# A change to a kernel

A Trainium2 kernel in Tile. Each change is traced through the code before it is run; then its result is given, and at the end why.

## The kernel

This version passes the check below. Parts that the changes do not touch are left out, as marked.

~~~python
import math
from contextlib import ExitStack
import numpy as np
import concourse.bass as bass
import concourse.tile as tile
from concourse import bass_utils, mybir
F32 = mybir.dt.float32
U8 = mybir.dt.uint8
AF = mybir.ActivationFunctionType
ALU = mybir.AluOpType
AX = mybir.AxisListType
PSUM = bass.MemoryType.PSUM
B, S, D = 16, 100, 128
NT = B * S
G4 = 4 * S
NG = B // 4
CK = 1444
CD = 96
CA = CD + 1
NCH = 12
CKP = NCH * 128
NH = 16
BIG = 1e30
MARK = -3e38
LAMBDA_INIT = 0.8 - 0.6 * math.exp(-0.3)
def _pack(parts, axis):
    at, n = {}, 0
    for name, a in parts:
        at[name] = (n, a.shape[axis])
        n += a.shape[axis]
    return np.ascontiguousarray(np.concatenate([a for _, a in parts], axis=axis)), at
def _layout(i):
    f = np.float32
    arr = {}
    row = lambda name: i[name].reshape(1, -1)
    col = lambda v: np.ascontiguousarray(v.reshape(-1, 128).T)
    ctx = i["ctx_768"]
    arr["ctxT"] = np.concatenate([ctx.transpose(0, 2, 1), np.ones((B, 1, CK), f)], axis=1)
    cn = np.zeros((B, CKP, CA), f)
    cn[:, :CK, :CD] = ctx
    cn[:, :CK, CD] = 1.0
# ... lines 42 to 47 stand in the diff
        ("l0_bo", row("L0_attn_b_out")), ("l0x_bo", row("L0_xattn_bo")), ("l0_bg", row("L0_ffn_gate_b")),
        ("l1_eb", row("L1_ffn_expert_bias")), ("l1_sb2", row("L1_ffn_sb2")),
        ("l2_sub", row("L2_attn_subln_w")),
        ("l2_lq1", row("L2_attn_lq1")), ("l2_lk1", row("L2_attn_lk1")),
        ("l2_lq2", row("L2_attn_lq2")), ("l2_lk2", row("L2_attn_lk2")),
        ("l2x_bo", row("L2_xattn_bo")), ("l2_b2", i["L2_ffn_b2"][0:1]),
        ("l2_gamma", row("L2_ffn_gamma")), ("l2_beta", row("L2_ffn_beta")),
        ("l3_bq", row("L3_attn_bq")), ("l3_bk", row("L3_attn_bk")), ("l3_bv", row("L3_attn_bv")),
        ("l3_bo", row("L3_attn_bo")), ("l3x_b2", row("L3_xattn_b2")),
        ("l3x_go", row("L3_xattn_g_norm_out")), ("l3x_bo", row("L3_xattn_b_norm_out")),
        ("l3_bg", row("L3_ffn_bg")), ("mg", i["L3_xattn_mod_gate"].reshape(1, 1)),
    ]
    arr["rowv"], rat = _pack(rows, 1)
    cols = [
        ("l0_g", col(i["L0_attn_ln_g"])), ("l0_b", col(i["L0_attn_ln_b"])),
        ("l0_bqk", col(i["L0_attn_b_qkv"][:256])),
        ("l1_b1", np.concatenate([col(i["L1_ffn_b1"]), col(i["L1_ffn_sb1"])], axis=1)),
        ("l1_b3", np.concatenate([col(i["L1_ffn_b3"]), col(i["L1_ffn_sb3"])], axis=1)),
        ("l2_bng", col(i["L2_attn_bn_gamma"])), ("l2_bnb", col(i["L2_attn_bn_beta"])),
        ("l2_b1", col(i["L2_ffn_b1"][0])),
        ("fi", col(i["L3_xattn_b_film_in"])), ("fo", col(i["L3_xattn_b_film_out"])),
        ("g_in", col(i["L3_xattn_g_norm_in"])), ("b_in", col(i["L3_xattn_b_norm_in"])),
        ("g_ffn", col(i["L3_xattn_g_ffn"])), ("b_ffn", col(i["L3_xattn_b_ffn"])),
        ("l3x_b1", col(i["L3_xattn_b1"])),
        ("log_dt", col(i["L3_xattn_log_dt"])), ("D", col(i["L3_xattn_D_skip"])),
        ("A_re", i["L3_xattn_A_re"]), ("A_im", i["L3_xattn_A_im"]),
        ("C_re", i["L3_xattn_C_re"]), ("C_im", i["L3_xattn_C_im"]),
    ]
    arr["colv"], cat = _pack(cols, 1)
    p, q = np.arange(128)[:, None], np.arange(128)[None, :]
    tri = np.where(p >= q, 0.0, -BIG)[:, :S]
    tri3 = np.where(p >= q, 5.0, -10000.0)[:, :S]
# ... lines 80 to 86 stand in the diff
    arr["cst"], kat = _pack([(n, np.asarray(a, f)) for n, a in consts], 1)
    wts = [
        ("l0_qkv", np.concatenate([i["L0_attn_w_qkv"], i["L0_attn_w_ent"]]).T), ("l0_out", i["L0_attn_w_out"].T),
        ("l0_gw", i["L0_ffn_gate_w"]),
        ("l1_qkv", i["L1_attn_w_attn"].T), ("l1_out", i["L1_attn_w_proj"].T), ("l1_gw", i["L1_ffn_gate_w"].T),
        ("l2_qk", np.concatenate([i["L2_attn_" + n] for n in ("q1_w", "q2_w", "k1_w", "k2_w")]).T),
        ("l2_v", i["L2_attn_v_w"].T),
        ("l2_c", i["L2_attn_c_w"].T.reshape(2, 128, 128).transpose(1, 0, 2).reshape(128, 256)),
        ("l2_w1", i["L2_ffn_w1"][0]),
        ("l2_w2", i["L2_ffn_w2"][0].reshape(4, 128, 128).transpose(1, 0, 2).reshape(128, 512)),
        ("l3_qkv", np.concatenate([i["L3_attn_Wq"], i["L3_attn_Wk"], i["L3_attn_Wv"]]).T),
        ("l3_out", i["L3_attn_Wo"].T),
        ("l3x_fi", i["L3_xattn_W_film_in"]), ("l3x_fo", i["L3_xattn_W_film_out"]),
        ("l3x_w1", i["L3_xattn_W1"]),
        ("l3x_w2", i["L3_xattn_W2"].reshape(4, 128, 128).transpose(1, 0, 2).reshape(128, 512)),
        ("l3_gw", i["L3_ffn_wg"].T),
    ]
    arr["wts"], wat = _pack(wts, 1)
    def heads(w, nh):
        d = w.shape[0] // nh
        return w.reshape(nh, d, w.shape[1]).transpose(1, 0, 2)
    def cross(tag, wqT, wk, wv, nh, bq, wo):
        d = wqT.shape[0] // nh
        parts = [("q", heads(wqT, nh).reshape(d, -1)), ("k", heads(wk.T, nh).reshape(d, -1))]
        if bq is not None:
            parts.append(("bq", np.ascontiguousarray(bq.reshape(nh, d).T)))
        if wo is not None:
            parts += [("v", heads(wv.T, nh).reshape(d, -1)), ("o", heads(wo, nh).reshape(d, -1))]
        arr[tag], at = _pack(parts, 1)
        return at
    z = lambda n: np.zeros((1, n), f)
    up = lambda w, b: np.concatenate([w, b.reshape(1, -1)])
# ... lines 119 to 123 left out
    arr["l1x_v"] = up(i["L1_xattn_Wv"].T, i["L1_xattn_bv"])
    qa, qb = np.zeros((128, 2, 4, 32), f), np.zeros((128, 2, 1), f)
    ka, va = np.zeros((CA, 2, 4, 32), f), np.zeros((CA, 2, 4, 32), f)
    hm, so = np.zeros((4, 32, 4), f), np.zeros((4, 32, 4, NH, 9), f)
    uk, uv = up(i["L2_xattn_wk"], i["L2_xattn_bk"]), up(i["L2_xattn_wv"], i["L2_xattn_bv"])
    for r in range(4):
        for a in range(4):
# ... lines 131 to 137 left out
            so[r, o + np.arange(9), a, h, np.arange(9)] = 1.0
    arr["l2x"], xat["l2x"] = _pack([
        ("q", qa.reshape(128, 256)), ("bq", qb.reshape(128, 2)), ("hm", hm.reshape(128, 4)),
        ("so", so.reshape(128, 576)), ("wo", i["L2_xattn_wo"])], 1)
    arr["l2xk"], xat["l2xk"] = _pack([("k", ka.reshape(CA, 256)), ("v", va.reshape(CA, 256))], 1)
    xat["l3x"] = cross("l3x", i["L3_xattn_Wq"].T, up(i["L3_xattn_Wk"], z(128)), None, 4, None, None)
    arr["l3x_v"] = i["L3_xattn_Wv"]
    def moe(wa, wb, wc):
        t = [w.transpose(1, 0, 2).reshape(128, -1) for w in (wa, wb)]
        t.append(wc.reshape(8, 4, 128, 128).transpose(2, 0, 1, 3).reshape(128, -1))
        return np.concatenate(t, axis=1)
    arr["l0f"] = moe(i["L0_ffn_w1"], i["L0_ffn_w3"], i["L0_ffn_w2"])
    arr["l3f"] = moe(i["L3_ffn_Wgate"].transpose(0, 2, 1), i["L3_ffn_Wup"].transpose(0, 2, 1),
                     i["L3_ffn_Wdown"].transpose(0, 2, 1))
    l1 = [np.concatenate([i["L1_ffn_" + a].reshape(1024, 128), i["L1_ffn_s" + a]]).T for a in ("w1", "w3")]
    w2 = np.concatenate([i["L1_ffn_w2"].transpose(0, 2, 1).reshape(1024, 128), i["L1_ffn_sw2"].T])
    l1.append(w2.reshape(9, 128, 128).transpose(1, 0, 2).reshape(128, -1))
    arr["l1f"] = np.concatenate(l1, axis=1)
    arr["l1_b2"] = i["L1_ffn_b2"]
    return {k: np.ascontiguousarray(v) for k, v in arr.items()}, rat, cat, kat, wat, xat
class Decoder:
    def __init__(self, tc, ctx, ins, at, out):
        self.tc, self.nc, self.ins, self.out = tc, tc.nc, ins, out
        self.rat, self.cat, self.kat, self.wat, self.xat = at
        nc = self.nc
        cp = self.cp = ctx.enter_context(tc.tile_pool(name="const", bufs=1))
        self.fw = ctx.enter_context(tc.tile_pool(name="fw", bufs=1))
        self.X = cp.tile([S, B, D], F32, name="X")
        nc.sync.dma_start(out=self.X, in_=ins["x"])
        def load(name, rows=128, eng=None):
            n = ins[name].shape[-1]
            t = cp.tile([rows, n], F32, name=f"{name}_sb")
            (eng or nc.sync).dma_start(out=t, in_=ins[name])
# ... lines 171 to 173 left out
        nr = ins["rowv"].shape[-1]
        self.rowv = cp.tile([S, nr], F32, name="rowv_sb")
        nc.scalar.dma_start(out=self.rowv, in_=ins["rowv"].to_broadcast([S, nr]))
        self.wts = load("wts")
        self.l1_b2 = load("l1_b2", 16)
        self.l1x_v = load("l1x_v", CA)
        self.l3x_v = load("l3x_v", CD)
        tm = cp.tile([S, B], U8, name="tm8")
        nc.scalar.dma_start(out=tm, in_=ins["tmask"])
        self.tm = cp.tile([S, B], F32, name="tm")
        nc.vector.tensor_copy(self.tm, tm)
        self.ident = self.k("ident")
# ... lines 186 to 193 left out
    def k(self, n):
        a, w = self.kat[n]
        return self.cst[:, a : a + w]
# ... lines 197 to 202 left out
    def w(self, n, lo=0, width=None):
        a, w = self.wat[n]
        return self.wts[:, a + lo : a + (w if width is None else lo + width)]
    def copy(self, out, in_):
        self.flip ^= 1
        if self.flip:
            self.nc.vector.tensor_copy(out, in_)
        else:
            self.nc.scalar.copy(out, in_)
    def ln(self, pool, src, dst, eps):
        nc = self.nc
        st = pool.tile([S, B, 6], F32, tag="ln_st", name="ln_st")
# ... lines 215 to 219 left out
        nc.scalar.activation(sd, mv[:, :, 1], AF.Sqrt, bias=self.eps[eps][:S])
        rs = pool.tile([S, B], F32, tag="ln_rs", name="ln_rs")
        nc.vector.reciprocal(rs, sd)
        for b in range(B):
            eng = nc.gpsimd if b % 2 else nc.vector
            eng.tensor_scalar(dst[:, b, :], src[:, b, :], mv[:, b, 0:1], rs[:, b : b + 1], ALU.subtract, ALU.mult)
    def turn(self, psp, src, dst, scale=None, bias=None):
        nc = self.nc
        for g in range(NG):
            ps = psp.tile([128, 512], F32, tag="ps", name="ps_turn")
            for j in range(4):
                nc.tensor.transpose(ps[:, j * S : (j + 1) * S], src[:, 4 * g + j, :], self.ident[:S, :S])
            o = dst[:, g * G4 : (g + 1) * G4]
            if scale is None:
                self.copy(o, ps[:, :G4])
            else:
                nc.vector.tensor_scalar(o, ps[:, :G4], scale, bias, ALU.mult, ALU.add)
    def add_rows(self, dst, row):
        self.nc.gpsimd.tensor_tensor(dst, dst, row.unsqueeze(1).to_broadcast([S, B, D]), ALU.add)
    def attn_scores(self, b, wp, psS, qT, kT, mask, mode):
# ... lines 240 to 269 left out
        nc.scalar.activation(
            sc.rearrange("p h k -> p (h k)"), sc.rearrange("p h k -> p (h k)"), AF.Exp,
            scale=(1.0 / 1.5 if mode == "clip" else 1.0),
        )
        return sc
    def attn_pv(self, wp, psT, psO, sc, va, dv):
        nc = self.nc
        pt = wp.tile([S, NH, S], F32, tag="pt", name="pt")
        for g in range(4):
            ps = psT.tile([128, 512], F32, tag="ps", name="ps_pt")
# ... lines 280 to 286 left out
        rs = wp.tile([S, NH], F32, tag="rs", name="rs")
# ... lines 288 to 292 left out
        ps = psT.tile([128, 512], F32, tag="ps", name="ps_ot")
# ... lines 294 to 305 left out
            ps = psp.tile([128, 512], F32, tag="ps", name="ps_proj")
# ... lines 307 to 314 left out
    def attn_pools(self, st):
        tc = self.tc
        wp = st.enter_context(tc.tile_pool(name="wp", bufs=2))
        w1 = st.enter_context(tc.tile_pool(name="w1", bufs=1))
        psS = st.enter_context(tc.tile_pool(name="psS", bufs=2, space=PSUM))
        psT = st.enter_context(tc.tile_pool(name="psT", bufs=2, space=PSUM))
        psO = st.enter_context(tc.tile_pool(name="psO", bufs=2, space=PSUM))
        return wp, w1, psS, psT, psO
    def l0_attn(self):
        nc = self.nc
        with ExitStack() as st:
            wp, w1, psS, psT, psO = self.attn_pools(st)
# ... lines 327 to 355 left out
    def attn_loop(self, wp, psS, psT, psO, qT, kT, mask, mode, va, wo, scale):
        nc = self.nc
        nxt = self.attn_scores(0, wp, psS, qT, kT, mask, mode)
        for b in range(B):
# ... lines 360 to 362 left out
            pv, rs = self.attn_pv(wp, psT, psO, sc, va[:, b], 8)
# ... lines 364 to 369 left out
        nc.vector.tensor_reduce(s, src, AX.X, ALU.add, apply_absolute_value=True)
        ones = w1.tile([128, 128], F32, tag="ones", name="ones")
        nc.vector.memset(ones, 1.0)
        ps = psO.tile([128, 512], F32, tag="po", name="ps_q")
# ... lines 374 to 385 left out
    def l1_attn(self):
        nc = self.nc
        with ExitStack() as st:
            wp, w1, psS, psT, psO = self.attn_pools(st)
# ... lines 390 to 399 left out
            for b in range(B):
# ... lines 401 to 403 left out
                self.copy(va[:, b, :, 0:8], ps[:S, :128].rearrange("p (h e) -> p h e", h=NH))
            self.attn_loop(wp, psS, psT, psO, qT, kT, self.k("tri")[:S], "add", va, wo, 1.0)
    def l2_attn(self):
        nc = self.nc
        with ExitStack() as st:
            wp, w1, psS, psT, psO = self.attn_pools(st)
            self.ln(w1, self.X, self.XN, 1e-5)
            self.turn(psT, self.XN, self.XT)
            XT = self.XT
            bst = w1.tile([128, NG, 6], F32, name="bst")
            for g in range(NG):
# ... lines 415 to 418 left out
            nc.scalar.activation(bsd, bmv[:, 1:2], AF.Sqrt, bias=self.eps[1e-5])
# ... lines 420 to 422 left out
            for g in range(NG):
                v = XT[:, g * G4 : (g + 1) * G4]
                nc.vector.tensor_scalar(v, v, bmv[:, 0:1], brs, ALU.subtract, ALU.mult)
                nc.gpsimd.tensor_scalar(v, v, self.c("l2_bnb"), None, ALU.add)
            t = []
            for j in range(4):
                d = w1.tile([128, NT], F32, name=f"qk{j}")
                self.project(psT, self.w("l2_qk", 128 * j, 128), XT, d, None, 1.0 / math.sqrt(8.0) if j < 2 else 1.0)
                t.append(d)
            va = w1.tile([S, B, NH, 17], F32, name="va")
            nc.gpsimd.memset(va[:, :, :, 16:17], 1.0)
            for b in range(B):
# ... lines 435 to 437 left out
                self.copy(va[:, b, :, 0:16], ps[:S, :256].rearrange("p (h e) -> p h e", h=NH))
            e = []
            for j in (1, 2):
                pr = w1.tile([S, 8], F32, name=f"lp{j}")
                nc.vector.tensor_tensor(pr, self.r(f"l2_lq{j}"), self.r(f"l2_lk{j}"), ALU.mult)
                sm = w1.tile([S, 1], F32, name=f"ls{j}")
                nc.vector.tensor_reduce(sm, pr, AX.X, ALU.add)
                nc.scalar.activation(sm, sm, AF.Exp)
                e.append(sm)
            nlam = w1.tile([S, 1], F32, name="nlam")
            nc.vector.tensor_tensor(nlam, e[1], e[0], ALU.subtract)
# ... lines 449 to 451 left out
            def scores(u):
                b, j = divmod(u, 2)
                return self.attn_scores(b, wp, psS, t[j], t[2 + j], None, "none")
            nxt = scores(0)
            for u in range(2 * B):
                b, j = divmod(u, 2)
                sc = nxt
                if u + 1 < 2 * B:
                    nxt = scores(u + 1)
                pv, rs = self.attn_pv(wp, psT, psO, sc, va[:, b], 16)
                if j == 0:
                    y1 = wp.tile([S, NH, 16], F32, tag="y1", name="y1")
                    nc.vector.tensor_tensor(y1, pv[:, :, 0:16], rs.unsqueeze(2).to_broadcast([S, NH, 16]), ALU.mult)
                    continue
                y = Y[:, b]
                nc.vector.tensor_scalar(rs, rs, nlam, None, ALU.mult)
                y2 = wp.tile([S, NH, 16], F32, tag="y2", name="y2")
                nc.vector.tensor_tensor(y2, pv[:, :, 0:16], rs.unsqueeze(2).to_broadcast([S, NH, 16]), ALU.mult)
# ... lines 470 to 473 left out
            nc.scalar.activation(ss, ss, AF.Sqrt, bias=self.eps[1e-5][:S], scale=1.0 / 16.0)
# ... lines 475 to 478 left out
            for b in range(B):
# ... lines 480 to 482 left out
                self.attn_out(b, wp, psT, psO, o.rearrange("p h e -> p (h e)"), self.w("l2_c"), 1.0)
    def l3_attn(self):
        nc = self.nc
        with ExitStack() as st:
            wp, w1, psS, psT, psO = self.attn_pools(st)
            self.ln(w1, self.X, self.XN, 1e-5)
            self.turn(psT, self.XN, self.XT)
# ... lines 490 to 492 left out
            qk = [w1.tile([S, B, NH, 8], F32, name=f"tm{j}") for j in range(2)]
# ... lines 494 to 497 left out
            for b in range(B):
# ... lines 499 to 501 left out
                for j, bias in enumerate(("l3_bq", "l3_bk", "l3_bv")):
                    d = va[:, b, :, 0:8] if j == 2 else qk[j][:, b]
                    nc.vector.tensor_tensor(d, v3(ps[:S, 128 * j : 128 * j + 128]), v3(self.r(bias)), ALU.add)
                for j in range(2):
                    sq = wp.tile([S, NH, 8], F32, tag="sq", name="sq")
                    nc.gpsimd.tensor_tensor(sq, qk[j][:, b], qk[j][:, b], ALU.mult)
                    nc.vector.tensor_reduce(ss[j][:, b, :], sq, AX.X, ALU.add)
            qkT = []
            for j in range(2):
# ... lines 511 to 516 left out
                for b in range(B):
                    nc.gpsimd.tensor_tensor(
                        qk[j][:, b], qk[j][:, b], rn[:, b, :].unsqueeze(2).to_broadcast([S, NH, 8]), ALU.mult
                    )
                d = w1.tile([128, NT], F32, name=f"qkT{j}")
                self.turn(psT, qk[j].rearrange("p b h e -> p b (h e)"), d)
                qkT.append(d)
            self.attn_loop(wp, psS, psT, psO, qkT[0], qkT[1], self.k("tri3")[:S], "clip", va, self.w("l3_out"), 0.5)
    def xattn_weights(self, tag, nh, d, scale, xw, psA):
        nc, at = self.nc, self.xat[tag]
        raw = self.fw.tile([128, 12288], F32, tag="big", name=f"{tag}_raw")
        n = self.ins[tag].shape[-1]
        nc.sync.dma_start(out=raw[:d, :n], in_=self.ins[tag])
        v = {}
        for key, (a, w) in at.items():
            v[key] = raw[:d, a : a + w].rearrange("p (h e) -> p h e", h=nh)
        wqk = xw.tile([128, nh, CA], F32, name=f"{tag}_wqk")
        for h0 in range(0, nh, 5):
            m = min(5, nh - h0)
            ps = psA.tile([128, 512], F32, tag="ps", name="ps_w")
            for j in range(m):
                nc.tensor.matmul(ps[:, j * CA : (j + 1) * CA], lhsT=v["q"][:, h0 + j, :], rhs=v["k"][:, h0 + j, :],
                                 start=True, stop=True)
            nc.scalar.mul(wqk[:, h0 : h0 + m, :].rearrange("p h e -> p (h e)"), ps[:, : m * CA], scale)
        cq = xw.tile([CA, nh], F32, name=f"{tag}_cq")
        if "bq" in v:
            ps = psA.tile([128, 512], F32, tag="ps", name="ps_w")
            for h in range(nh):
                nc.tensor.matmul(ps[:CA, h : h + 1], lhsT=v["k"][:, h, :], rhs=v["bq"][:, h, :], start=True, stop=True)
            nc.vector.tensor_scalar(cq, ps[:CA, :nh], scale, None, ALU.mult)
        else:
            nc.vector.memset(cq, 0.0)
        if "o" not in v:
            return wqk, cq, None
        wvo = xw.tile([CA, nh, D], F32, name=f"{tag}_wvo")
        for h0 in range(0, nh, 4):
            m = min(4, nh - h0)
            ps = psA.tile([128, 512], F32, tag="ps", name="ps_w")
            for j in range(m):
                nc.tensor.matmul(ps[:CA, j * D : (j + 1) * D], lhsT=v["v"][:, h0 + j, :], rhs=v["o"][:, h0 + j, :],
# ... lines 557 to 565 stand in the diff
            for j in range(m):
                nc.tensor.matmul(ps[:CA, j * S : (j + 1) * S], lhsT=wqk[:, h0 + j, :],
                                 rhs=self.XT[:, b * S : (b + 1) * S], start=True, stop=True)
            nc.vector.tensor_tensor(
                qk[:, h0 : h0 + m, :], ps[:CA, : m * S].rearrange("p (h q) -> p h q", h=m),
                cq[:, h0 : h0 + m].unsqueeze(2).to_broadcast([CA, m, S]), ALU.add,
            )
        return qk
    def xattn(self, tag, nh, d, scale, bo, taps=False):
        nc, tc, ins = self.nc, self.tc, self.ins
        with ExitStack() as st:
            xw = st.enter_context(tc.tile_pool(name="xw", bufs=1))
            wp = st.enter_context(tc.tile_pool(name="wp", bufs=2))
            cx = st.enter_context(tc.tile_pool(name="cx", bufs=2))
            psS = st.enter_context(tc.tile_pool(name="psS", bufs=2, space=PSUM))
            psA = st.enter_context(tc.tile_pool(name="psA", bufs=2, space=PSUM))
            s4 = self.s4d_pools(st) if taps else None
            wqk, cq, wvo = self.xattn_weights(tag, nh, d, scale, xw, psA)
            if wvo is None:
                wvo = self.l1x_v.unsqueeze(1)
            P = []
            for j in range(2):
                t = xw.tile([128, CKP], F32, name=f"P{j}")
                nc.gpsimd.memset(t[:, CK:], 0.0)
                P.append(t)
            self.ln(xw, self.X, self.XN, 1e-5)
            self.turn(psA, self.XN, self.XT)
            if bo is not None:
                self.add_rows(self.X, bo)
            R = nh * S
            units = [(b, r0, min(128, R - r0)) for b in range(B) for r0 in range(0, R, 128)]
            N = len(units)
            ctx, qks, sts, pts, tts = {}, {}, {}, {}, {}
            def fetch(b):
                ct = cx.tile([CA, CK], F32, tag="ct", name="ct")
                nc.sync.dma_start(out=ct[:CD], in_=ins["ctxT"][b, :CD])
                nc.sync.dma_start(out=ct[CD:CA], in_=ins["ctxT"][b, CD:CA])
                cn = cx.tile([128, NCH, CA], F32, tag="cn", name="cn", bufs=3)
                nc.sync.dma_start(out=cn, in_=ins["ctxn"][b])
                ctx[b] = ct, cn
            def scores(u):
                b, r0, nr = units[u]
                if r0 == 0:
                    if b + 1 < B:
                        fetch(b + 1)
                    qks[b] = self.queries(b, nh, wqk, cq, wp, psA)
                q = qks[b].rearrange("p h q -> p (h q)")[:, r0 : r0 + nr]
                ps = psS.tile([128, CKP], F32, tag="s", name="ps_s")
                for n0 in range(0, CK, 512):
                    n1 = min(n0 + 512, CK)
                    nc.tensor.matmul(ps[:nr, n0:n1], lhsT=q, rhs=ctx[b][0][:, n0:n1], start=True, stop=True)
                nm = wp.tile([128, 1], F32, tag="nm", name="nm")
                nc.vector.tensor_reduce(nm[:nr], ps[:nr, :CK], AX.X, ALU.max, negate=True)
                nc.scalar.activation(P[u % 2][:nr, :CK], ps[:nr, :CK], AF.Exp, bias=nm[:nr])
                sts[u] = ps
            def turned(u):
                b, r0, nr = units[u]
                ps = sts.pop(u)
                pt = wp.tile([128, NCH, 128], F32, tag="pt", name="pt")
                p3 = ps.rearrange("p (c q) -> p c q", c=NCH)
                for c in range(NCH):
                    nc.tensor.transpose(p3[:, c, :nr], P[u % 2][:nr, c * 128 : (c + 1) * 128], self.ident[:nr, :nr])
                for g in range(3):
                    o, s = pt[:, 4 * g : 4 * g + 4, :nr], p3[:, 4 * g : 4 * g + 4, :nr]
                    if g == 1:
                        nc.vector.tensor_copy(o, s)
                    else:
                        nc.scalar.copy(o, s)
                pts[u] = pt
            def summed(u):
                b, r0, nr = units[u]
                pt, cn = pts.pop(u), ctx[b][1]
                ps = psA.tile([128, 512], F32, tag="ps", name="ps_t")
                for c in range(NCH):
                    nc.tensor.matmul(ps[:nr, :CA], lhsT=pt[:, c, :nr], rhs=cn[:, c, :],
                                     start=(c == 0), stop=(c == NCH - 1))
                rs = wp.tile([128, 1], F32, tag="rs", name="rs")
                nc.vector.reciprocal(rs[:nr], ps[:nr, CD:CA])
                tn = wp.tile([128, CA], F32, tag="tn", name="tn")
                nc.vector.tensor_scalar(tn[:nr], ps[:nr, :CA], rs[:nr], None, ALU.mult)
                pq = psA.tile([128, 512], F32, tag="ps", name="ps_tt")
                nc.tensor.transpose(pq[:CA, :nr], tn[:nr, :], self.ident[:nr, :nr])
                if r0 == 0:
                    tts[b] = wp.tile([CA, R], F32, tag="tt", name="tt")
                tt = tts[b]
                nc.vector.tensor_copy(tt[:, r0 : r0 + nr], pq[:CA, :nr])
                if r0 + nr == R:
                    po = psA.tile([128, 512], F32, tag="ps", name="ps_o")
                    for h in range(nh):
                        nc.tensor.matmul(po[:S, :D], lhsT=tt[:, h * S : (h + 1) * S], rhs=wvo[:, h, :],
                                         start=(h == 0), stop=(h == nh - 1))
                    nc.vector.tensor_tensor(self.X[:, b, :], po[:S, :D], self.X[:, b, :], ALU.add)
            fetch(0)
            for u in range(N + 2):
                if u < N:
                    scores(u)
# ... lines 662 to 667 left out
    def l2_xattn(self):
        nc, tc, ins = self.nc, self.tc, self.ins
        KC = 121
        keys = [(c, min(c + KC, CK)) for c in range(0, CK, KC)]
        NK, NB = len(keys), 3
        KW = 4 * KC
        wide = [(n, min(n + KW, CK)) for n in range(0, CK, KW)]
        NS, LEAD = 8 * NB, 4
        with ExitStack() as st:
            xw = st.enter_context(tc.tile_pool(name="xw", bufs=1))
            wp = st.enter_context(tc.tile_pool(name="wp", bufs=2))
            cx = st.enter_context(tc.tile_pool(name="cx", bufs=2))
            psS = st.enter_context(tc.tile_pool(name="psS", bufs=2, space=PSUM))
            psT = st.enter_context(tc.tile_pool(name="psT", bufs=2, space=PSUM))
            psO = st.enter_context(tc.tile_pool(name="psO", bufs=1, space=PSUM))
            def weights(tag, rows):
                n = ins[tag].shape[-1]
                t = xw.tile([rows, n], F32, name=f"{tag}_sb")
                nc.sync.dma_start(out=t, in_=ins[tag])
                return lambda k: t[:, self.xat[tag][k][0] : sum(self.xat[tag][k])]
            w, wk = weights("l2x", 128), weights("l2xk", CA)
            hm, bq = w("hm"), w("bq")
            two = lambda name: psS.tile([128, 2, 512], F32, tag="s", name=name)
            one = lambda name: psO.tile([128, 512], F32, tag="o", name=name)
            cts = {}
            def fetch(b):
                ct = cts[b] = cx.tile([CA, CK], F32, tag="ct", name="ct")
                nc.sync.dma_start(out=ct[:CD], in_=ins["ctxT"][b, :CD])
                nc.sync.dma_start(out=ct[CD:CA], in_=ins["ctxT"][b, CD:CA])
            fetch(0)
            fetch(1)
            self.ln(xw, self.X, self.XN, 1e-5)
            for g in range(NG):
                ps = psT.tile([128, 512], F32, tag="t", name="ps_turn")
                for j in range(4):
                    nc.tensor.transpose(ps[:, j * S : (j + 1) * S], self.XN[:, 4 * g + j, :], self.ident[:S, :S])
                self.copy(self.XT[:, g * G4 : (g + 1) * G4], ps[:, :G4])
# ... lines 705 to 707 left out
            for j in range(2):
                t = xw.tile([S, 2, 128], F32, name=f"MX{j}")
                nc.gpsimd.memset(t, 0.0)
                MX.append(t)
            Ks, Vs, q0s, q1s = {}, {}, {}, {}
            def queries(b, name, mx=None):
                ps = one("ps_q")
                for k in range(2):
                    o = ps[:, k * S : (k + 1) * S]
                    nc.tensor.matmul(o, lhsT=w("q")[:, 128 * k : 128 * k + 128], rhs=self.XT[:, b * S : (b + 1) * S],
                                     start=True, stop=mx is None)
                    if mx is not None:
                        nc.tensor.matmul(o, lhsT=mx[:, k, :], rhs=self.ident[:S, :S], start=False, stop=True)
                q = wp.tile([128, 4, S], F32, tag=name, name=name)
                nc.vector.scalar_tensor_tensor(
                    q[:, :3, :], ps[:, :S].unsqueeze(1).to_broadcast([128, 3, S]), bq[:, 0:1],
                    hm[:, :3].unsqueeze(2).to_broadcast([128, 3, S]), ALU.add, ALU.mult,
                )
                nc.vector.tensor_scalar(q[:, 3, :], ps[:, S : 2 * S], bq[:, 1:2], hm[:, 3:4], ALU.add, ALU.mult)
                return q
            def projections(b):
                if b >= 0:
                    ct = cts.pop(b)
                    V = Vs[b] = wp.tile([KC, NK, 256], F32, tag="V", name="V")
                    for c0 in range(0, NK, 2):
                        ps = one("ps_v")
                        for c in (c0, c0 + 1):
                            n0, n1 = keys[c]
# ... lines 736 to 750 left out
                for n0, n1 in wide:
                    K = wp.tile([128, 2, KW], F32, tag="K", name="K", bufs=7)
# ... lines 753 to 760 left out
            def maxima(b, i):
# ... lines 762 to 765 left out
                K = Ks[b][n]
                n0, n1 = wide[n]
# ... lines 768 to 780 left out
            def values(b, c, pt):
                n, V = keys[c][1] - keys[c][0], Vs[b]
                for k, cols in enumerate(blocks):
                    for r in range(0, 128, 32):
                        nc.tensor.matmul(O[r : r + 32, cols], lhsT=V[:n, c, 128 * k + r : 128 * k + r + 32],
                                         rhs=pt[:n, r // 32, cols], start=(c == 0 and k == 0), stop=(c == NK - 1),
                                         skip_group_check=True)
            done, pts = [], {}
            def attend(b, i):
                c, half = i // 2, 1 - i % 2
                n0, n1 = keys[c]
                if i % 2 == 0:
                    pts[b, c] = wp.tile([KC, 4, G4], F32, tag="pt", name="pt", bufs=3)
                pt, K, at = pts[b, c], Ks[b][c // 4], KC * (c % 4)
# ... lines 795 to 805 left out
            def after(b):
# ... lines 807 to 814 left out
                rs = wp.tile([S, NH], F32, tag="rs", name="rs")
# ... lines 816 to 819 left out
                pt = one("ps_ot")
# ... lines 821 to 853 left out
        ps = psM.tile([128, 512], F32, tag="ps", name="ps_lg")
# ... lines 855 to 872 left out
    def share(self, v, ne, w1, name, eps=0.0):
        nc = self.nc
        sm = w1.tile([S, B], F32, name=f"{name}_sm")
# ... lines 876 to 883 left out
    def top2(self, v, ne, w1):
        nc = self.nc
        rev = self.k("rev")[:S, 16 - ne : 16].unsqueeze(1).to_broadcast([S, B, ne])
        sel, cur = None, v
        for j in range(2):
# ... lines 889 to 897 left out
            if j == 0:
                sel = f
# ... lines 900 to 904 left out
    def ffn_pools(self, st):
        tc = self.tc
        w1 = st.enter_context(tc.tile_pool(name="w1", bufs=1))
        wp = st.enter_context(tc.tile_pool(name="wp", bufs=2))
        psG = st.enter_context(tc.tile_pool(name="psG", bufs=2, space=PSUM))
        psM = st.enter_context(tc.tile_pool(name="psM", bufs=2, space=PSUM))
        psO = st.enter_context(tc.tile_pool(name="psO", bufs=2, space=PSUM))
# ... lines 912 to 919 left out
    def moe(self, wt, gw, bg, on_probs):
        nc = self.nc
        with ExitStack() as st:
# ... lines 923 to 927 left out
            if on_probs:
                e = self.share(e, 8, w1, "pr")
                sel = self.top2(e, 8, w1)
            else:
                sel = self.top2(lg, 8, w1)
# ... lines 933 to 937 left out
            pend = None
# ... lines 939 to 948 left out
            for g in range(NG):
                xt = self.XT[:, g * G4 : (g + 1) * G4]
                for ex in range(8):
# ... lines 952 to 964 left out
                    pend = g, ex, h
            down(*pend)
    def l1_ffn(self, wt):
        nc = self.nc
        with ExitStack() as st:
# ... lines 970 to 977 left out
            sel = self.top2(lg, 16, w1)
# ... lines 979 to 982 left out
                ps = psM.tile([128, 512], F32, tag="ps", name="ps_gt")
# ... lines 984 to 1000 left out
            for g in range(NG):
                cols = slice(g * G4, (g + 1) * G4)
                h = wp.tile([128, 9, G4], F32, tag="h", name="h")
                for c in range(9):
# ... lines 1005 to 1011 left out
                    nc.scalar.activation(sl, pg[:, :G4], AF.Silu, bias=self.c("l1_b1", c))
                    nc.vector.scalar_tensor_tensor(h[:, c, :], pu[:, :G4], self.c("l1_b3", c), sl, ALU.add, ALU.mult)
                    if c < 8:
                        pb = psM.tile([128, 512], F32, tag="ps", name="ps_gb")
# ... lines 1016 to 1018 left out
    def l2_ffn(self):
        nc = self.nc
        with ExitStack() as st:
# ... lines 1022 to 1025 left out
            for g in range(NG):
                h = wp.tile([128, 4, G4], F32, tag="h", name="h")
                for c in range(4):
# ... lines 1029 to 1031 left out
                    nc.scalar.activation(h[:, c, :], pg[:, :G4], AF.Relu, bias=self.c("l2_b1", c))
# ... lines 1033 to 1042 left out
    def add_affine(self, z, g, b):
        nc = self.nc
        self.add_rows(self.X, self.r(b))
        for j in range(NG):
# ... lines 1047 to 1050 left out
    def s4d_pools(self, st):
        self.kern = self.cp.tile([128, S], F32, name="kern")
        return (st.enter_context(self.tc.tile_pool(name="s4", bufs=1)),
                st.enter_context(self.tc.tile_pool(name="s4w", bufs=2)))
    def s4d_kernel(self, p, pw):
        nc, kern = self.nc, self.kern
        V, NS = nc.vector, 64
        t = lambda n: p.tile([128, NS], F32, name=n)
        are, aim = self.c("A_re", 0, NS), self.c("A_im", 0, NS)
        cre, cim = self.c("C_re", 0, NS), self.c("C_im", 0, NS)
        dt = p.tile([128, 1], F32, name="dt")
        nc.scalar.activation(dt, self.c("log_dt"), AF.Exp)
# ... lines 1063 to 1066 left out
        nc.scalar.activation(ea, a, AF.Exp)
        lim, tn, e1, e2, near = t("lim"), t("tn"), t("e1"), t("e2"), t("near")
        V.tensor_scalar(lim, a, -1.0, 1.0, ALU.max, ALU.min)
        V.tensor_tensor(near, lim, a, ALU.is_equal)
        nc.scalar.activation(tn, lim, AF.Tanh, scale=0.5)
# ... lines 1072 to 1082 left out
        c2 = float(np.float32(2.0 * math.pi - c1))
# ... lines 1084 to 1091 left out
        nc.scalar.activation(sn, th, AF.Sin, scale=0.5)
        nc.scalar.activation(cs, ab, AF.Sin, scale=-0.5, bias=half)
# ... lines 1094 to 1107 left out
        def cmul(o, x, y, n):
# ... lines 1109 to 1113 left out
            V.tensor_tensor(o[0], u[0], u[1], ALU.subtract)
# ... lines 1115 to 1120 left out
        nm = p.tile([128, 1, 2, NS], F32, name="nm")
        cmul(at(nm, 0, 1), (one(cre), one(cim)), (one(z1), one(zi)), 1)
# ... lines 1123 to 1130 left out
        cmul(at(gt, 0, 1), at(nm, 0, 1), at(inv, 0, 1), 1)
# ... lines 1132 to 1151 left out
            g = gt[:, i].rearrange("p r n -> p (r n)").unsqueeze(1).to_broadcast([128, 10, 2 * NS])
            nc.gpsimd.tensor_tensor(pr, bt.rearrange("p j r n -> p j (r n)"), g, ALU.mult)
            V.tensor_reduce(kern[:, 10 * i : 10 * i + 10], pr, AX.X, ALU.add)
    def l3_xattn(self):
        nc, tc, ins = self.nc, self.tc, self.ins
        with ExitStack() as outer:
            lp = outer.enter_context(tc.tile_pool(name="lp", bufs=1))
            CT = lp.tile([128, NT], F32, name="CT")
            if self.kern is None:
                with ExitStack() as st:
                    self.s4d_kernel(*self.s4d_pools(st))
            kern = self.kern
            with ExitStack() as st:
# ... lines 1165 to 1231 stand in the diff
                                         start=(c == 0), stop=(c == NCH - 1))
                    cc = wp.tile([CD, S], F32, tag="cc", name="cc")
                    nc.scalar.copy(cc, pc[:CD, :S])
# ... lines 1235 to 1250 stand in the diff
                x0 = w1.tile([S, B, D], F32, name="x0")
                self.ln(w1, self.XN, x0, 1e-5)
                x1 = w1.tile([128, B, S], F32, name="x1")
                self.turn(psM, x0, fl(x1), self.c("g_in"), self.c("b_in"))
                mg = w1.tile([128, 1], F32, name="mg")
                a, _ = self.rat["mg"]
                nc.sync.dma_start(out=mg, in_=ins["rowv"][:, a : a + 1].to_broadcast([128, 1]))
                def film(wname, bname, v):
                    sb = w1.tile([128, 2], F32, name=f"{bname}_sb")
                    nc.vector.tensor_scalar(sb, self.c(bname, 0, 2), mg, None, ALU.mult)
                    nc.vector.tensor_scalar(sb[:, 0:1], sb[:, 0:1], 1.0, None, ALU.add)
                    for g in range(NG):
                        cols = slice(g * G4, (g + 1) * G4)
                        m = []
                        for j, tg in enumerate(("pg", "pu")):
# ... lines 1266 to 1269 left out
                            nc.scalar.activation(s, ps[:, :G4], AF.Identity, scale=mg, bias=sb[:, j : j + 1])
                            m.append(s)
# ... lines 1272 to 1283 left out
                for g in range(NG):
                    ps = psM.tile([128, 512], F32, tag="ps", name="ps_y")
                    for j in range(4):
                        nc.tensor.transpose(ps[:S, j * D : (j + 1) * D], y[:, 4 * g + j, :], self.ident)
# ... lines 1288 to 1292 left out
                for g in range(NG):
                    h = wp.tile([128, 4, G4], F32, tag="h", name="h")
                    for c in range(4):
# ... lines 1296 to 1298 left out
                        nc.scalar.activation(h[:, c, :], pg[:, :G4], AF.Gelu, bias=self.c("l3x_b1", c))
# ... lines 1300 to 1308 left out
    def run(self, layers):
# ... lines 1310 to 1333 left out
        for g in range(NG):
            b = slice(4 * g, 4 * g + 4)
            self.nc.sync.dma_start(out=self.out[:, b, :], in_=self.X[:, b, :])
def build(arrays, at, layers=range(12)):
    import concourse.bacc as bacc
    nc = bacc.Bacc("TRN2", target_bir_lowering=False, num_devices=1)
    ins = {
# ... lines 1341 to 1344 left out
    with tile.TileContext(nc) as tc, ExitStack() as ctx:
        Decoder(tc, ctx, ins, at, out).run(layers)
    return nc
def kernel(**inputs):
# ... lines 1349 to 1351 left out
    return np.ascontiguousarray(r.results[0]["out_x"].transpose(1, 0, 2))
~~~

## The check

Each version is built for the chip and then run in the instruction-level simulator with its race detector on. The run must end, and the outputs must be finite and agree with the reference within bounds. A version can fail by a data race, a semaphore race, a deadlock, NaN or inf, wrong values, a read of memory that it has not written, or a refusal by the build. The simulator fills memory that was never written with NaN and refuses most reads of bytes that still belong to an earlier tile. Tile gives a tile its slot at its first write; tiles of one tag take their slots in the order in which the code first writes them, while other ready work may be reordered; a deadlock over slots is found when the kernel is built.

## Change 1, to the kernel above

~~~diff
--- before.py
+++ after.py
@@ -42,6 +42,10 @@
     arr["ctxn"] = cn.reshape(B, NCH, 128, CA).transpose(0, 2, 1, 3)
     arr["x"] = i["x"].transpose(1, 0, 2)
     arr["tmask"] = i["mask_BxS_bf1"].T.copy().view(np.uint8)
+    tm = i["mask_BxS_bf1"].view(np.uint8)
+    own = tm[:, np.arange(384) % S].reshape(B, 3, 128).transpose(2, 0, 1).reshape(128, 3 * B)
+    rest = tm[4 * np.arange(NG)[None, :] + np.arange(128)[:, None] // 32, 68 + np.arange(128)[:, None] % 32]
+    arr["tmr"] = np.concatenate([own, rest], axis=1)
     arr["vmask"] = i["mask_BxS2_bf1"].view(np.uint8)
     rows = [
         ("l0_bv", np.concatenate([i["L0_attn_b_qkv"][256:], i["L0_attn_b_ent"]]).reshape(1, -1)),
@@ -80,7 +84,13 @@
     e = np.arange(16)[:, None, None]
     sel = np.zeros((128, 8, 128))
     sel[:16] = e == 2 * np.arange(8)[None, :, None] + (np.arange(128) // 64)[None, None, :]
+    tok = np.zeros((128, 4, S))
+    tok[np.arange(384) % 128, np.arange(384) // 128, np.arange(384) % S] = 1.0
+    for r in range(16, 128):
+        if r % 32 >= 16:
+            tok[r, 3, 68 + r % 32] = 1.0
     consts = [
+        ("tok", tok.reshape(128, -1)),
         ("ident", (p == q)), ("hmask", p // 8 == np.arange(NH)[None, :]), ("tri", tri), ("tri3", tri3),
         ("rev", np.broadcast_to(16.0 - np.arange(16), (128, 16))), ("sel", sel.reshape(128, -1)),
     ]
@@ -557,9 +567,9 @@
                                  start=True, stop=True)
             self.copy(wvo[:, h0 : h0 + m, :].rearrange("p h e -> p (h e)"), ps[:CA, : m * D])
         return wqk, cq, wvo
-    def queries(self, b, nh, wqk, cq, wp, psA):
-        nc = self.nc
-        qk = wp.tile([CA, nh, S], F32, tag="qk", name="qk")
+    def queries(self, b, nh, wqk, cq, wp, psA, bufs=2):
+        nc = self.nc
+        qk = wp.tile([CA, nh, S], F32, tag="qk", name="qk", bufs=bufs)
         for h0 in range(0, nh, 4):
             m = min(4, nh - h0)
             ps = psA.tile([128, 512], F32, tag="ps", name="ps_qk")
@@ -1165,67 +1175,83 @@
                 xw = st.enter_context(tc.tile_pool(name="xw", bufs=1))
                 wp = st.enter_context(tc.tile_pool(name="wp", bufs=2))
                 cx = st.enter_context(tc.tile_pool(name="cx", bufs=2))
-                psS = st.enter_context(tc.tile_pool(name="psS", bufs=2, space=PSUM))
+                psS = st.enter_context(tc.tile_pool(name="psS", bufs=1, space=PSUM))
+                psT = st.enter_context(tc.tile_pool(name="psT", bufs=1, space=PSUM))
                 psA = st.enter_context(tc.tile_pool(name="psA", bufs=2, space=PSUM))
                 wqk, cq, _ = self.xattn_weights("l3x", 4, 32, 1.0 / math.sqrt(32.0), xw, psA)
                 nc.vector.memset(cq[CD:CA, :], 1.0)
                 self.ln(xw, self.X, self.XN, 1e-5)
                 self.turn(psA, self.XN, self.XT)
-                tm4 = xw.tile([S, B], F32, name="tm4")
-                nc.vector.tensor_scalar(tm4, self.tm, 0.25, None, ALU.mult)
-                AM = []
-                for j in range(2):
-                    t = xw.tile([S, CKP], F32, name=f"AM{j}")
+                NU = 3
+                t8 = xw.tile([128, NU * B + NG], U8, name="tmr8")
+                nc.sync.dma_start(out=t8, in_=ins["tmr"])
+                tmr = xw.tile([128, NU * B + NG], F32, name="tmr")
+                nc.vector.tensor_copy(tmr, t8)
+                nc.vector.tensor_scalar(tmr, tmr, 0.25, None, ALU.mult)
+                sel = self.k("tok").rearrange("p (u q) -> p u q", u=NU + 1)
+                EX = []
+                for j in range(4):
+                    t = xw.tile([128, CKP], F32, name=f"EX{j}")
                     nc.gpsimd.memset(t[:, CK:], 0.0)
-                    AM.append(t)
-                ctx = {}
+                    EX.append(t)
+                ctx, qks, acc = {}, {}, {}
                 def fetch(b):
-                    ct = cx.tile([CA, CK], F32, tag="ct", name="ct")
+                    ct = cx.tile([CA, CK], F32, tag="ct", name="ct", bufs=5)
                     nc.sync.dma_start(out=ct[:CD], in_=ins["ctxT"][b, :CD])
-                    vm = cx.tile([CA, CK], U8, tag="vm", name="vm")
+                    vm = cx.tile([CA, CK], U8, tag="vm", name="vm", bufs=1)
                     nc.sync.dma_start(out=vm[CD:CA], in_=ins["vmask"][b : b + 1])
                     nc.gpsimd.tensor_scalar(ct[CD:CA], vm[CD:CA], -1.0, BIG, ALU.add, ALU.mult)
-                    cn = cx.tile([128, NCH, CA], F32, tag="cn", name="cn", bufs=3)
+                    ctx[b] = ct
+                def keys(b):
+                    cn = cx.tile([128, NCH, CA], F32, tag="cn", name="cn")
                     nc.sync.dma_start(out=cn, in_=ins["ctxn"][b])
-                    ctx[b] = ct, cn
-                def head(b, h, qk):
-                    ct, am = ctx[b][0], AM[b % 2]
+                    return cn
+                def scores(g, b, u):
                     ps = psS.tile([128, CKP], F32, tag="s", name="ps_s")
+                    rest = [(j, 4 * g + j) for j in range(4)] if b is None else [(None, b)]
                     for n0 in range(0, CK, 512):
                         n1 = min(n0 + 512, CK)
-                        nc.tensor.matmul(ps[:S, n0:n1], lhsT=qk[:, h, :], rhs=ct[:, n0:n1], start=True, stop=True)
-                    s = ps[:S, :CK]
-                    wk = wp.tile([S, CK], F32, tag="wk", name="wk")
-                    m8 = wp.tile([S, 4, 8], F32, tag="m8", name="m8")
+                        for j, bb in rest:
+                            q = qks[bb].rearrange("p h q -> p (h q)")
+                            if j is None:
+                                o, q = ps[:, n0:n1], q[:, 128 * u : 128 * u + 128]
+                            else:
+                                o, q = ps[32 * j : 32 * j + 32, n0:n1], q[:, 4 * S - 32 :]
+                            nc.tensor.matmul(o, lhsT=q, rhs=ctx[bb][:, n0:n1], start=True, stop=True)
+                    return ps
+                def weigh(ps, ex, tm, u):
+                    s = ps[:, :CK]
+                    wk = wp.tile([128, CK], F32, tag="wk", name="wk")
+                    m8 = wp.tile([128, 4, 8], F32, tag="m8", name="m8")
+                    nm = wp.tile([128, 1], F32, tag="nm", name="nm")
                     cur = s
                     for j in range(4):
                         nc.vector.max(m8[:, j, :], cur)
+                        if j == 0:
+                            nc.gpsimd.tensor_scalar(nm, m8[:, 0, 0:1], -1.0, None, ALU.mult)
+                            nc.scalar.activation(ex[:, :CK], s, AF.Exp, bias=nm)
                         nc.vector.match_replace(wk, m8[:, j, :], cur, MARK)
                         cur = wk
-                    nm = wp.tile([S, 1], F32, tag="nm", name="nm")
-                    nc.vector.tensor_scalar(nm, m8[:, 0, 0:1], -1.0, None, ALU.mult)
-                    ex = wp.tile([S, CK], F32, tag="ex", name="ex")
-                    nc.scalar.activation(ex, s, AF.Exp, bias=nm)
-                    sm = wp.tile([S, 1], F32, tag="sm", name="sm")
-                    nc.vector.scalar_tensor_tensor(ex, wk, MARK, ex, ALU.is_equal, ALU.mult, accum_out=sm)
+                    e8 = wp.tile([128, 32], F32, tag="e8", name="e8")
+                    sm = wp.tile([128, 1], F32, tag="sm", name="sm")
+                    nc.scalar.activation(e8, m8.rearrange("p a b -> p (a b)"), AF.Exp, bias=nm, accum_out=sm)
+                    nc.scalar.activation(wk, wk, AF.Exp, bias=nm)
+                    nc.gpsimd.tensor_tensor(ex[:, :CK], ex[:, :CK], wk, ALU.subtract)
                     nc.vector.scalar_tensor_tensor(sm, m8[:, 0, 0:1], -0.5 * BIG, sm, ALU.is_gt, ALU.mult)
-                    rs = wp.tile([S, 1], F32, tag="rs", name="rs")
+                    rs = wp.tile([128, 1], F32, tag="rs", name="rs")
                     nc.vector.reciprocal(rs, sm)
-                    nc.vector.tensor_tensor(rs, rs, tm4[:, b : b + 1], ALU.mult)
-                    if h == 0:
-                        nc.scalar.activation(am[:, :CK], ex, AF.Copy, scale=rs)
-                    else:
-                        nc.scalar.activation(ex, ex, AF.Copy, scale=rs)
-                        nc.gpsimd.tensor_tensor(am[:, :CK], am[:, :CK], ex, ALU.add)
-                def mean(b):
-                    am, cn = AM[b % 2], ctx[b][1]
-                    ps = psS.tile([128, CKP], F32, tag="s", name="ps_am")
-                    p3 = ps.rearrange("p (c q) -> p c q", c=NCH)
+                    rw = wp.tile([128, S], F32, tag="rw%d" % (u == NU), name="rw")
+                    nc.gpsimd.tensor_scalar(rw, sel[:, u, :], rs, tm, ALU.mult, ALU.mult)
+                    return rw
+                def gather(b, ex, rw, r0, r1, first, last):
+                    if first:
+                        acc[b] = psT.tile([128, 3, 512], F32, tag="m", name="ps_m")
                     for c in range(NCH):
-                        nc.tensor.transpose(p3[:, c, :S], am[:, c * 128 : (c + 1) * 128], self.ident[:S, :S])
+                        nc.tensor.matmul(acc[b][:, c // 4, (c % 4) * S : (c % 4 + 1) * S], lhsT=ex[r0:r1, c * 128 : (c + 1) * 128],
+                                         rhs=rw[r0:r1], start=first and c % 4 == 0, stop=last, skip_group_check=True)
+                def mean(b, cn):
                     pt = wp.tile([128, NCH, S], F32, tag="pt", name="pt", bufs=1)
-                    for g in range(3):
-                        nc.scalar.copy(pt[:, 4 * g : 4 * g + 4, :], p3[:, 4 * g : 4 * g + 4, :S])
+                    nc.scalar.copy(pt.rearrange("p (g c) q -> p g (c q)", g=3), acc.pop(b)[:, :, : 4 * S])
                     pc = psA.tile([128, 512], F32, tag="ps", name="ps_c")
                     for c in range(NCH):
                         nc.tensor.matmul(pc[:CD, :S], lhsT=cn[:, c, :CD], rhs=pt[:, c, :],
@@ -1235,16 +1261,48 @@
                     pd = psA.tile([128, 512], F32, tag="ps", name="ps_ct")
                     nc.tensor.matmul(pd[:, :S], lhsT=self.l3x_v, rhs=cc, start=True, stop=True)
                     nc.scalar.copy(CT[:, b * S : (b + 1) * S], pd[:, :S])
-                fetch(0)
-                for b in range(B):
-                    if b + 1 < B:
-                        fetch(b + 1)
-                    qk = self.queries(b, 4, wqk, cq, wp, psA)
-                    for h in range(4):
-                        head(b, h, qk)
-                        if h == 1 and b > 0:
-                            mean(b - 1)
-                mean(B - 1)
+                units = []
+                for g in range(NG):
+                    units.append((g, None, NU))
+                    units += [(g, b, u) for b in range(4 * g, 4 * g + 4) for u in range(NU)]
+                for b in range(4):
+                    fetch(b)
+                pend, left, nx, cns = None, {}, 0, {}
+                def begin(i):
+                    g, b, u = units[i]
+                    if b is None:
+                        for bb in range(4 * g, 4 * g + 4):
+                            qks[bb] = self.queries(bb, 4, wqk, cq, wp, psA, 5)
+                    return scores(g, b, u)
+                ps = begin(0)
+                for i, (g, b, u) in enumerate(units):
+                    ex = EX[2 + g % 2] if b is None else EX[nx % 2]
+                    tm = tmr[:, NU * B + g : NU * B + g + 1] if b is None else tmr[:, NU * b + u : NU * b + u + 1]
+                    rw = weigh(ps, ex, tm, u)
+                    if b is None:
+                        left[g] = ex, rw
+                    else:
+                        nx += 1
+                        if u == 0:
+                            cns[b] = keys(b)
+                        if u == NU - 1 and b + 4 < B:
+                            fetch(b + 4)
+                    if i + 1 < len(units):
+                        ps = begin(i + 1)
+                    if pend is not None:
+                        b0, u0, ex0, rw0 = pend
+                        gather(b0, ex0, rw0, 0, 128, u0 == 0, False)
+                        if u0 == NU - 1:
+                            j = b0 % 4
+                            gather(b0, *left[b0 // 4], 32 * j, 32 * j + 32, False, True)
+                            mean(b0, cns.pop(b0))
+                        pend = None
+                    if b is not None:
+                        pend = b, u, ex, rw
+                b0, u0, ex0, rw0 = pend
+                gather(b0, ex0, rw0, 0, 128, False, False)
+                gather(b0, *left[b0 // 4], 96, 128, False, True)
+                mean(b0, cns.pop(b0))
             with ExitStack() as st:
                 w1, wp, psG, psM, psO = self.ffn_pools(st)
                 fl = lambda a: a.rearrange("p b t -> p (b t)")
~~~

### Trace

1. Hunks in order.
- `_layout` adds `arr["tmr"]`, uint8 [128, 52].
- `tok` [128, 400] joins `cst`, adding 1600 B per partition.
- `queries` gains `bufs`, default 2.
- In `l3_xattn`, `psS` drops to one slot. `psT` (one slot) appears, `tmr` replaces `tm4`, and four `EX` tiles replace two `AM` tiles. `ct` has 5 slots, `vm` 1, `cn` 2.
- `head` becomes `scores` and `weigh` over 128 packed rows. `gather` replaces scaling plus transposes, and `mean` reads `acc`.
- The driver loop runs over `units`, with a rest unit first in each group.

2. Row packing. The rows are h*100+q, 400 in all. Units 0..2 take rows 0..383. The rest unit takes `q[:, 4 * S - 32 :]`, columns 368..399, of which 368..383 are duplicates. `tok` for u=3 is set only where `r % 32 >= 16`, at 68 + r%32 = 84..99, which is q of rows 384..399. Rows 368..383 are q 68..83 and get zero there. Each row therefore counts once. A middle row, 200, has u=1, partition 72 and q=0, and `arange(384) % S` gives 0.

3. Masks. `own` goes (16,3,128) -> (128,16,3), so its column is 3b+u, matching `NU * b + u`. `rest` indexes batch 4g + r//32 and token 68 + r%32, at most 99, in column 48+g. Both agree with the lookups. The DRAM dtype of `tmr` is set in left-out lines (1341 to 1344).

4. PSUM space. A `ps_s` tile is 1536*4 = 6144 B, 3 banks. `ps_m` [128,3,512] takes 3 and `psA` takes 2. The total is 8 of 8.

5. SBUF space, per partition with 32 B padding.
- `xw`: EX 24576, wqk 1568, tmr8 and tmr 288, cq 32, layer norm about 640; near 27100.
- `wp`: qk 5*1600 = 8000, wk 2*5792 = 11584, m8 256, e8 256, nm, sm and rs 192, the two rw tags 4*416 = 1664, pt 4800, cc 832; 27584.
- `cx`: ct 5*5792 = 28960, vm 1472, cn 2*4672 = 9344; 39776.
- `CT`: 6400.
- Constants: wts about 20700, cst 7136, rowv about 8100, colv 1216, X, XN and XT 22784 if they are the only large ones, small ones about 2000, `fw` 49152; about 111000.
The sum is near 211900 against about 212,800. The entropy widths and lines 171 to 173 and 186 to 193 are not printed, so the exact total cannot be formed. It is tight, but the printed part fits.

6. Do the rest scores collide in PSUM? Four matmuls write `ps[32 * j : 32 * j + 32, n0:n1]` with start=True. The Trainium skill's PSUM page gives the zero region as bank times the quadrants written, so j=1 does not clear j=0. All 128 partitions of columns 0..1443 are written before `nc.vector.max` reads them. Each lhsT has 97 rows from partition 0, and the output starts at 0/32/64/96, which are column tile positions.

7. Does `ex - exp(wk)` isolate the top 32? The first exp reads `s` with bias `nm`. `wk` holds the same floats except at 32 places with MARK. Unreplaced keys give identical exps and cancel to exactly 0. At the marks, -3e38 + nm is finite even for nm = 1e30, and exp gives 0. The sum over `m8` is the sum of the same 32 exps. A fully masked row would give sm = 0 and an infinite reciprocal; the old code also multiplied by that infinity, so such a row did not arise. The duplicated rest rows are real rows with finite rs, so zero times rs is 0.

8. Operand legality. In `weigh`, GpSimd touches only `m8`, `nm`, `ex`, `wk`, `sel`, `rs`, `tm` and `rw`, all in SBUF. The two pointer scalars in `rw` are both F32. ScalarE reads PSUM in `mean` over three banks into [128,3,400]; `pt.rearrange("p (g c) q -> p g (c q)", g=3)` has that shape.

9. Accumulation in `acc`. Gather u=0 uses start only at c = 0, 4, 8, the first write in each bank. The next three chunks of the bank find clear bits and overwrite disjoint columns. Units 1, 2 and the rest add. Chunk c sits at bank c//4, column (c%4)*100, and `mean` unpacks it that way. For c=11, ex columns 1444..1535 are the memset zeros, so no NaN enters.

10. Is the 32-row gather in the same bank a row-tile conflict? `ex[32j:32j+32]` uses row tile 32j after full 128-row matmuls. The conflict concerns different row tiles of one tiling mode, which occupy separate array rows and can run together. Here the full matmul occupies every row, and all twelve rest matmuls share one row tile. The next `acc` tile waits for `mean`'s copy. Base partition 96 at j=3 is listed by the skill's TensorE page as a tile position. No overlapping pair of disjoint row tiles is found.

11. Slots of `ct`. fetch(0..3) fill four. At (0,2) fetch(4) takes the fifth. At (1,2) fetch(5) needs ct0, last read by scores(0,2), issued earlier. At (3,2) fetch(7) needs ct2, whose reads are all issued, and it precedes `begin(i + 1)` for group 1, which reads ct4..7. For b of 12 or more nothing is fetched.

12. Slots of `qk`. Group 1 makes four tiles with five slots: slot 5, then those of qks 0, 1, 2. All group 0 scores are already issued. Group 3 behaves alike.

13. Slots of `cn`, `rw` and `acc`. keys(b) at (b,0) needs the slot of b-2, whose mean ran in the iteration after (b-2,2). rw0: weigh(i+1) needs rw(i-1), gathered in iteration i. rw1 alternates per group: left[0] is still needed while the group 1 rest unit is weighed, and two slots cover that. acc[b] is first written after mean(b-1) released the single slot. `psS` with one slot is rewritten only after weigh's reads of it. No cycle appears.

14. EX reuse. weigh(i) writes EX[nx%2] and the pending gather reads the other. Across a group boundary the pending gather is issued in the rest iteration, before the next own weigh. Rest tiles use EX[2] and EX[3] by group parity. At the tail, (15,2) is gathered, then left[3] rows 96..128, then mean(15).

15. Weighing. No certain fault was found. The riskiest new access is the shared-bank accumulation in `acc`, closed by `start=first and c % 4 == 0` with one accumulator slot. The remaining risk is a build refusal, from the near-full SBUF or from the 32-row operand at partition 96. The forecast is a pass.

Verdict before the run: it passes the check (chance of passing: 77 in 100).

### Result

The version passed the check. It also gave the right result on a Trainium2 chip.

## Why change 1 passed

A near version deadlocked:

~~~text
DeadlockException: Deadlock detected!
Tile qk_28691 (needed by I-28697, InstTensorTensor from kernel.py::579) is waiting for a slot of tag 'qk' (without tag= or offset=, a tile's tag is its name) of pool 'wp' (bufs=2); all of that tag's slots are held by qk_28677, qk_28684.
Tile ps_s_28741 (needed by I-28742, InstMatmult from kernel.py::1220) is waiting for a slot of tag 's' of pool 'psS' (bufs=1); all of that tag's slots are held by ps_s_28705.
[cut]
~~~

From that version to this one:

~~~diff
--- before.py
+++ after.py
@@ -568,7 +568,7 @@
             self.copy(wvo[:, h0 : h0 + m, :].rearrange("p h e -> p (h e)"), ps[:CA, : m * D])
         return wqk, cq, wvo
-    def queries(self, b, nh, wqk, cq, wp, psA):
-        nc = self.nc
-        qk = wp.tile([CA, nh, S], F32, tag="qk", name="qk")
+    def queries(self, b, nh, wqk, cq, wp, psA, bufs=2):
+        nc = self.nc
+        qk = wp.tile([CA, nh, S], F32, tag="qk", name="qk", bufs=bufs)
         for h0 in range(0, nh, 4):
             m = min(4, nh - h0)
@@ -1199,5 +1199,5 @@
                     ct = cx.tile([CA, CK], F32, tag="ct", name="ct", bufs=5)
                     nc.sync.dma_start(out=ct[:CD], in_=ins["ctxT"][b, :CD])
-                    vm = cx.tile([CA, CK], U8, tag="vm", name="vm")
+                    vm = cx.tile([CA, CK], U8, tag="vm", name="vm", bufs=1)
                     nc.sync.dma_start(out=vm[CD:CA], in_=ins["vmask"][b : b + 1])
                     nc.gpsimd.tensor_scalar(ct[CD:CA], vm[CD:CA], -1.0, BIG, ALU.add, ALU.mult)
@@ -1273,7 +1273,5 @@
                     if b is None:
                         for bb in range(4 * g, 4 * g + 4):
-                            qks[bb] = self.queries(bb, 4, wqk, cq, wp, psA)
-                    elif u == 0 and b + 4 < B:
-                        pass
+                            qks[bb] = self.queries(bb, 4, wqk, cq, wp, psA, 5)
                     return scores(g, b, u)
                 ps = begin(0)
~~~

The easiest place to break was the packed rest unit. `begin` creates four query tiles with `for bb in range(4 * g, 4 * g + 4)` before `scores` issues any matmul that reads them, and the own units of batches 4g to 4g+3 read them later.

The line that keeps this right is `qk = wp.tile([CA, nh, S], F32, tag="qk", name="qk", bufs=bufs)`, called with 5. In group 0 the four tiles fit at once. At each later boundary the free fifth slot serves the first new tile, and the other three take slots of the previous group, whose score matmuls are all already issued.

The near version left `qk` at the pool's `bufs=2`. Its message says `qk_28691` waits while `qk_28677` and `qk_28684` hold both slots: likely the third batch's queries of group 0. Those two cannot be released: the own-unit score matmuls that still read them (line 1220) wait for the slot of `psS`, which `ps_s_28705`, the rest unit's tile, holds until its matmuls have read the third and fourth query tiles. The wait on `ps_s_28705` is part of the same cycle, as `psS` has one slot.

The rule comes from the code and the message: tiles live together under one tag need at least that many slots. Apart from `bufs`, `queries` has the same lines in the kernel before the change, where one batch's tile was made and consumed per trip, so two slots were enough. The near version gave no program.

The trace in hindsight. Step 12 decided it: "four tiles with five slots", all earlier scores issued.

Step 5's figures add up: `wp` is 27584 (8000 + 11584 + 256 + 256 + 192 + 1664 + 4800 + 832), and the sum is near 211900 against about 212,800. That leaves only about 900 B for what lines 171 to 173 and 186 to 193 and the unprinted widths may add, so the step was an estimate. The pass shows that the kernel fits.

Step 3 left the `tmr` dtype to lines 1341 to 1344. Step 7's "such a row did not arise" was inferred. The passes in simulator and on chip settle the space, the dtype and the operand at partition 96 for these inputs.

To carry over. When a change batches several producer calls ahead of their first consumer, count the tiles of that tag live together, across the group boundary too, against the `bufs` that reaches the tile call.
